# Reordered start-up schedule for the first two blocks: weight turning, PSUM bank rotation, operand splitting, and the overlay of raw weight storage

A Trainium2 kernel in raw Bass, reviewed for correctness before it was run.

## The reference

~~~python
import numpy as np
import jax
import jax.numpy as jnp
def _softmax(x, axis=-1):
    return jax.nn.softmax(x, axis=axis)
def _gelu(x):
    return jax.nn.gelu(x, approximate=True)
def _silu(x):
    return jax.nn.silu(x)
def _sigmoid(x):
    return jax.nn.sigmoid(x)
def _layernorm(x, axis=-1, eps=1e-05):
    m = jnp.mean(x, axis=axis, keepdims=True)
    v = jnp.var(x, axis=axis, keepdims=True)
    return (x - m) / jnp.sqrt(v + eps)
def _scatter_add(tgt, idx, src, axis=0):
    return tgt.at[idx].add(src)
def _segment_sum(src, seg, n):
    return jax.ops.segment_sum(src, seg, n)
kernel_name = 'mk_adaln_ffn_d1_seqx_r4_cbbf86'
def setup_inputs(seed: int=0):
    np.random.seed(seed)
    _w = jnp.asarray
    def _rec_inputs():
        import jax
        import jax.numpy as jnp
        _rk = jax.random.key(seed)
        x = -7.109e-05 + 0.9999 * jax.random.normal(jax.random.fold_in(_rk, 1), (64, 64, 1024), jnp.float32)
        _lenS = 64 - jax.random.randint(jax.random.fold_in(_rk, 7), (64,), 0, max(1, 64 // 4) + 1, jnp.int32)
        _lenS2 = 64 - jax.random.randint(jax.random.fold_in(_rk, 8), (64,), 0, max(1, 64 // 4) + 1, jnp.int32)
        itok_B_0_15 = jax.random.randint(jax.random.fold_in(_rk, 11), (64,), 0, 16, jnp.int32)
        return (x, itok_B_0_15)
    x, itok_B_0_15 = _rec_inputs()
    def _L0_cond_setup():
        import jax, jax.numpy as jnp
        import numpy as np
        B, C, T = (64, 64, 1024)
        S, D = (16, 64)
        key = jax.random.key(seed)
        k1, k2, k3 = jax.random.split(key, 3)
        x = jax.random.normal(k1, (B, C, T), dtype=jnp.float32)
        condition = jax.random.randint(k2, (B,), 0, S, dtype=jnp.int64)
        bound = float(np.sqrt(6.0 / C))
        weights = jax.random.uniform(k3, (S, C, D), dtype=jnp.float32, minval=-bound, maxval=bound)
        return {'x': x, 'condition': condition, 'weights': weights}
    _L0_cond_all = _L0_cond_setup()
    _L0_cond_in = {k: v for k, v in _L0_cond_all.items() if k in ('weights',)}
    del _L0_cond_all
    def _L0_ffn_setup():
        import jax, jax.numpy as jnp
        import numpy as np
        NUM_EXPERTS = 4
        HIDDEN = 1024
        RANK = 8
        ALPHA = 8.0
        SCALE = ALPHA / RANK
        key = jax.random.key(seed)
        ks = jax.random.split(key, 6)
        B, T, H, E, R = (4, 1024, HIDDEN, NUM_EXPERTS, RANK)
        x = jax.random.normal(ks[0], (B, T, H), dtype=jnp.float32)
        W_up = jax.random.normal(ks[1], (H, H), dtype=jnp.float32) / np.sqrt(H)
        gate_w = jax.random.normal(ks[2], (E, H), dtype=jnp.float32) / np.sqrt(H)
        expert_bias = jnp.zeros((E,), dtype=jnp.float32)
        lora_A = jax.random.normal(ks[3], (E, R, H), dtype=jnp.float32) / np.sqrt(H)
        lora_B = jax.random.normal(ks[4], (E, H, R), dtype=jnp.float32) * 0.01
        return {'x': x, 'W_up': W_up, 'gate_w': gate_w, 'expert_bias': expert_bias, 'lora_A': lora_A, 'lora_B': lora_B}
    _L0_ffn_all = _L0_ffn_setup()
    _L0_ffn_in = {k: v for k, v in _L0_ffn_all.items() if k in ('W_up', 'gate_w', 'expert_bias', 'lora_A', 'lora_B')}
    del _L0_ffn_all
    return {'x': x, 'itok_B_0_15': itok_B_0_15, 'L0_cond_weights': _L0_cond_in['weights'], 'L0_ffn_W_up': _L0_ffn_in['W_up'], 'L0_ffn_gate_w': _L0_ffn_in['gate_w'], 'L0_ffn_expert_bias': _L0_ffn_in['expert_bias'], 'L0_ffn_lora_A': _L0_ffn_in['lora_A'], 'L0_ffn_lora_B': _L0_ffn_in['lora_B']}
def reference(x, itok_B_0_15, L0_cond_weights, L0_ffn_W_up, L0_ffn_gate_w, L0_ffn_expert_bias, L0_ffn_lora_A, L0_ffn_lora_B):
    import jax
    import jax.numpy as jnp
    def _L0_cond_ref(x, condition, weights):
        import jax, jax.numpy as jnp
        import numpy as np
        B, C, T = (64, 64, 1024)
        S, D = (16, 64)
        W = weights[condition]
        return jnp.einsum('bct,bcd->bdt', x, W)
    def _L0_ffn_ref(x, W_up, gate_w, expert_bias, lora_A, lora_B):
        import jax, jax.numpy as jnp
        import numpy as np
        NUM_EXPERTS = 4
        HIDDEN = 1024
        RANK = 8
        ALPHA = 8.0
        SCALE = ALPHA / RANK
        B, T, H = x.shape
        E = gate_w.shape[0]
        x_flat = x.reshape(-1, H)
        logits = x_flat @ gate_w.T + expert_bias
        top1 = jnp.argmax(logits, axis=-1)
        one_hot = jax.nn.one_hot(top1, E, dtype=x_flat.dtype)
        base_out = jnp.einsum('bth,oh->bto', x, W_up)
        z = jnp.einsum('nh,erh->ner', x_flat, lora_A)
        d = jnp.einsum('ner,ehr->neh', z, lora_B) * SCALE
        delta = jnp.einsum('neh,ne->nh', d, one_hot)
        return base_out + delta.reshape(B, T, H)
    x = x + _L0_ffn_ref(_L0_cond_ref(x, itok_B_0_15, L0_cond_weights), L0_ffn_W_up, L0_ffn_gate_w, L0_ffn_expert_bias, L0_ffn_lora_A, L0_ffn_lora_B)
    return x
_drawn_inputs = setup_inputs
def setup_inputs(seed=0):
    import zlib
    import numpy as np
    out = dict(_drawn_inputs(seed))
    spreads = {'L0_ffn_expert_bias': (0.0, 0.1)}
    factors = {}
    for name, (base, spread) in spreads.items():
        noise = np.random.default_rng([zlib.crc32(name.encode()), seed]).standard_normal(out[name].shape)
        drawn = base * np.exp(spread * noise) if base else spread * noise
        out[name] = jnp.asarray(drawn.astype(out[name].dtype))
    for name, factor in factors.items():
        out[name] = (out[name] * factor).astype(out[name].dtype)
    return out
~~~

## The kernel before

This version passed the check below.

Parts that the change does not touch are left out, as marked.

~~~python
import concourse.bass as bass
from concourse import mybir
from contextlib import ExitStack
def adaln_ffn_kernel(
    nc: bass.Bass,
    x: bass.AP,
    cond_index: bass.AP,
    cond_weights: bass.AP,
    w_up: bass.AP,
    gate_w: bass.AP,
    expert_bias: bass.AP,
    lora_a: bass.AP,
    lora_b: bass.AP,
    out: bass.AP,
):
    fp32 = mybir.dt.float32
    fp32r = mybir.dt.float32r
    i32 = mybir.dt.int32
    ALU = mybir.AluOpType
    ACT = mybir.ActivationFunctionType
    AX = mybir.AxisListType
    B, C, T = x.shape
    S, _, D = cond_weights.shape
    O, _ = w_up.shape
    E, R, _ = lora_a.shape
    P = 128
    KC = T // P
    OC = O // P
    KH = KC // 2
    OH = OC // 2
    HALF = T // 2
    ER = E * R
    GC = E + ER
    BANK = 512
    QUARTER = BANK // 2
    BLOCKS = B // 4
    WARM_UP = 54
    ROUTE_STEPS = 7
    assert C == D and 2 * D == P and HALF == BANK and O == T and BLOCKS % 2 == 0
    x_pairs = x.rearrange("(n b) c t -> n (b c) t", b=2)
    cond_rows = cond_weights.rearrange("s c d -> c s d")
    out_pairs = out.rearrange("(n b) c t -> n (b c) t", b=2)
    OPS = ["a11", "a12", "a22", "s1", "s2", "s4", "s3"]
    ROUTED = ["a11", "a12", "s2", "s3"]
    WIDE = BANK + GC
    ctx = ExitStack()
    with ctx:
        def sb(name, shape, dt):
            return ctx.enter_context(nc.sbuf_tensor(name, shape, dt))
        def banks(name, n):
            return ctx.enter_context(nc.psum_tensor(name, [P, n, BANK], fp32))
        def sem(name):
            return ctx.enter_context(nc.semaphore(name))
        w_of, hl = {}, {}
        for op in ("a11", "a12", "s2", "s1", "s4"):
            w_of[op] = sb("w_" + op, [P, 2, KH, WIDE if op in ROUTED else BANK], fp32r)
        cond_hl = sb("cond_hl", [P, S, 2, D], fp32r)
# ... lines 58 to 68 left out
        a12 = sb("a12", [P, BANK], fp32)
        a21 = sb("a21", [P, BANK], fp32)
        a22 = sb("a22", [P, BANK], fp32)
        s1_sum = sb("s1_sum", [P, BANK], fp32)
        s2_sum = sb("s2_sum", [P, BANK], fp32)
        for op in ("a11", "a12", "s2", "s1"):
            hl[op] = sb("hl_" + op, [P, 2, KH, P], fp32r)
        partial = sb("partial", [P, GC], fp32)
        scores = sb("scores", [P, GC], fp32)
        best = sb("best", [P, 1], fp32)
        ranks = sb("ranks", [P, E], fp32)
        first = sb("first", [P, 1], fp32)
        z_sel = sb("z_sel", [P, ER], fp32)
        z_parts = sb("z_parts", [P, 4, ER], fp32)
        z_t = [sb(f"z_t{t}", [P, P], fp32r) for t in range(2)]
        raw = ExitStack()
        w_raw = raw.enter_context(nc.sbuf_tensor("w_raw", [P, OC, T], fp32))
        cond_sb = raw.enter_context(nc.sbuf_tensor("cond_sb", [P, S, D], fp32))
        lora_b4 = raw.enter_context(nc.sbuf_tensor("lora_b4", [P, OC, 4, ER], fp32))
        router_sb = raw.enter_context(nc.sbuf_tensor("router_sb", [GC, T], fp32))
        lora_b_sb = raw.enter_context(nc.sbuf_tensor("lora_b_sb", [P, E, OC, R], fp32))
        raw.close()
        w_of["s3"] = sb("w_s3", [P, 2, KH, WIDE], fp32r)
        w_of["a22"] = sb("w_a22", [P, 2, KH, BANK], fp32r)
        for op in ("s4", "s3", "a22"):
            hl[op] = sb("hl_" + op, [P, 2, KH, P], fp32r)
        bank_x = banks("bank_x", 2)
        bank_y = banks("bank_y", 2)
        bank_b = banks("bank_b", 1)
        bank_c = banks("bank_c", 1)
        y_ps = banks("y_ps", 2)
        chains = [bank_x, bank_y]
        ident_zero = sem("ident_zero")
        ident_done = sem("ident_done")
# ... lines 103 to 148 left out
        c22_out = sem("c22_out")
        block = ctx.enter_context(nc.Block())
        def in_blocks(eng, period):
            with eng.Fori(0, BLOCKS // 2 - 1) as group:
                for n in range(2):
                    period(group * 2 + (n + 1), (n + 1) % 2, False)
            period(BLOCKS - 1, (BLOCKS - 1) % 2, True)
        def wide(ap):
            return ap.rearrange("q (a n) -> q a n", a=2)
        def x_part(par, t, half):
            return x_sb[:, 2 * par + t, half * BANK:(half + 1) * BANK]
        def halves_of(bank):
            return bank[:, :, :].rearrange("q n (g a d) -> q (n g) a d", a=2, d=D)
        FIRST_Y = [(y_ps, y_small), (bank_x, s1_sum), (bank_y, s2_sum), (y_ps, y_small)]
        S3_CUTS = list(range(0, KH * WIDE, BANK)) + [KH * WIDE]
        S3_PARTS = len(S3_CUTS) - 1
        bb, bc, y0, y1 = (bank_b, 0), (bank_c, 0), (y_ps, 0), (y_ps, 1)
        x0, x1, p0, p1 = (bank_x, 0), (bank_x, 1), (bank_y, 0), (bank_y, 1)
        TURNS = [("a11", 0, bb), ("a12", 0, bc), ("a11", 1, x0), ("a12", 1, x1), ("a11", 2, bb), ("a12", 2, bc),
                 ("gate", 0, p0), ("s4", 0, p1), ("a11", 3, bb), ("a12", 3, bc), ("s2", 0, y0), ("s4", 1, y1),
                 ("s2", 1, bb), ("s4", 2, bc), ("s2", 2, y0), ("s4", 3, y1), ("s2", 3, bb),
                 ("lora", 0, bc), ("lora", 1, y0), ("s1", 0, y1), ("s1", 1, bc), ("s1", 2, y0), ("s1", 3, y1),
                 ("a22", 0, bc), ("a22", 1, y0), ("a22", 2, y1), ("a22", 3, y0),
                 ("s3", 0, y1), ("s3", 1, y0), ("s3", 2, y1), ("s3", 3, y0), ("s3", 4, y1)]
        GROUPS = [(op, c) for op, c, _ in TURNS]
        BANK_OF = [bank for _, _, bank in TURNS]
        FREED_BY = []
        for g in range(len(GROUPS)):
            same = [f for f in range(g) if BANK_OF[f] == BANK_OF[g]]
            FREED_BY.append(same[-1] + 1 if same else 0)
        LAST_OF = {op: 1 + max(g for g, (o, _) in enumerate(GROUPS) if o == op) for op, _ in GROUPS}
        AT = {name: g for g, name in enumerate(GROUPS)}
        def turn_bank(g):
            bank, n = BANK_OF[g]
            return bank[:, n, :]
        def turn_target(op, c, part):
            at = c * P + (GC if op in ROUTED and c >= 2 else 0)
            return w_of[op][:, part, :, at:at + P]
        def gate_target(op, part):
            return w_of[op][:, part, :, QUARTER:QUARTER + GC]
        def flat_part(op, part, r):
            return w_of[op][:, part, :, :].rearrange("q k n -> q (k n)")[:, S3_CUTS[r]:S3_CUTS[r + 1]]
        def lora_columns(ap, h):
            return ap.rearrange("q (p j) -> q j p", j=OC)[:, h * OH:(h + 1) * OH, :]
        LOW_ROWS = slice(2 * ER, 4 * ER)
        @block.sync
        def _(sp):
            sp.dma_start(x_sb[:, 0, :], x_pairs[0]).then_inc(x_loaded[0], 16)
            sp.dma_start(cond_sb[C:2 * C, :, :], cond_rows).then_inc(cond_loaded, 16)
            sp.dma_start(index_sb[:, :], cond_index.rearrange("(a n) -> a n", a=1)).then_inc(index_loaded, 16)
            sp.dma_start(x_sb[:, 1, :], x_pairs[1]).then_inc(x_loaded[1], 16)
            for n in range(OC):
                c = n // 2 + OH * (n % 2)
                sp.dma_start(w_raw[:, c, :], w_up[c * P:(c + 1) * P, :]).then_inc(w_up_loaded[c], 16)
            for s in range(2, 4):
                sp.dma_start(x_sb[:, s, :], x_pairs[s]).then_inc(x_loaded[s], 16)
            def store(q, par, t, half):
                sp.dma_start(out_pairs[2 * q + t, :, half * BANK:(half + 1) * BANK], x_part(par, t, half))\
                    .then_inc(stored[t], 16)
            def load(q, par, t):
                sp.dma_start(x_sb[:, 2 * par + t, :], x_pairs[2 * q + 4 + t]).then_inc(x_loaded[2 * par + t], 16)
            def period(q, par, closing):
                sp.wait_ge(c11_out, q + 1)
# ... lines 212 to 234 left out
        def _(pool):
# ... lines 236 to 242 left out
            pool.dma_start(router_sb[0:E, :], gate_w).then_inc(router_loaded, 16)
            pool.dma_start(router_sb[E:GC, :], lora_a.rearrange("e r t -> (e r) t")).then_inc(router_loaded, 16)
            pool.dma_start(lora_b_sb[:, :, :, :], lora_b.rearrange("e (p j) r -> p e j r", p=P))\
                .then_inc(lora_b_loaded, 16)
# ... lines 247 to 250 left out
            for n in range(4):
                pool.tensor_copy(lora_b4[:, :, n, :].rearrange("p j (e r) -> p j e r", e=E),
                                 lora_b_sb[:, :, :, :].rearrange("p e j r -> p j e r")).then_inc(lora_b_copied, 1)
            def add_s1(q):
                pool.wait_ge(y_summed, 4 * q + 4)
                pool.tensor_tensor(s1_sum[:, :], a21[:, :], a22[:, :], ALU.add).then_inc(s1_added, 1)
            def add_s2(q):
                pool.wait_ge(s1_added, q + 1)
                pool.tensor_tensor(s2_sum[:, :], s1_sum[:, :], a11[:, :], ALU.subtract).then_inc(s2_added, 1)
            def add_s3(q):
                pool.tensor_tensor(a21[:, :], a11[:, :], a21[:, :], ALU.subtract).then_inc(s3_added, 1)
            def add_s4(q):
                pool.wait_ge(s2_added, q + 1)
                pool.wait_ge(low["a12"], q + 1)
                pool.tensor_tensor(a12[:, :], a12[:, :], s2_sum[:, :], ALU.subtract).then_inc(s4_added, 1)
            def add_t1_t2(c):
                b11 = w_raw[:, c, 0:HALF]
                b12, b22 = w_raw[:, OH + c, 0:HALF], w_raw[:, OH + c, HALF:T]
                pool.wait_ge(w_up_loaded[OH + c], 16)
                pool.wait_ge(turned, AT["a11", c] + 1)
                pool.tensor_tensor(b11, b12, b11, ALU.subtract).then_inc(t1_added, 1)
                pool.wait_ge(t1_added, c + 1)
                pool.tensor_tensor(b12, b22, b11, ALU.subtract).then_inc(t2_added, 1)
            def add_t4(c):
                b21, t2 = w_raw[:, c, HALF:T], w_raw[:, OH + c, 0:HALF]
                pool.wait_ge(t2_added, c + 1)
                pool.wait_ge(turned, AT["a12", c] + 1)
                pool.tensor_tensor(b21, b21, t2, ALU.subtract).then_inc(t4_added, 1)
            def split_x(q, par, t):
                for b in range(2):
                    rows, other = slice(b * C, (b + 1) * C), slice((1 - b) * C, (2 - b) * C)
                    pool.wait_ge(x_high, 4 * q + 2 * t + b + 1)
                    pool.wait_ge(x_low, 4 * q + 2 * t + b)
                    pool.tensor_tensor(x_hl[other, t, b, :], x_sb[rows, 2 * par + t, :],
                                       x_hl[rows, t, b, :].bitcast(fp32), ALU.subtract).then_inc(x_low, 1)
            for c in range(2):
                add_t1_t2(c)
            add_s1(0)
            add_s2(0)
            for c in range(2, OH):
                add_t1_t2(c)
            for c in range(OH):
                add_t4(c)
            add_s4(0)
            add_s3(0)
            pool.wait_ge(s4_added, 1)
            pool.wait_ge(s3_added, 1)
            for t in range(2):
                split_x(1, 1, t)
            pool.wait_ge(x_low, 8)
            def period(q, par, closing):
                pool.wait_ge(low["s1"], q)
                add_s1(q)
                pool.wait_ge(low["s2"], q)
                add_s2(q)
                add_s4(q)
                add_s3(q)
            in_blocks(pool, period)
        @block.scalar
        def _(act):
            act.dma_start(cond_sb[0:C, :, :], cond_rows).then_inc(cond_loaded, 16)
            def split_x(q, par, t, used, halves=(0, 1)):
                act.wait_ge(x_loaded[2 * par + t], 8 * (q - par) + 16)
                if used:
                    act.wait_ge(y_done, 4 * q - 2 + 2 * t)
                for b in halves:
                    rows = slice(b * C, (b + 1) * C)
                    act.activation(x_hl[rows, t, b, :], x_sb[rows, 2 * par + t, :], ACT.Copy).then_inc(x_high, 1)
            def move_small_y(q, t, h, bank=y_ps, to=y_small):
                act.wait_ge(y_done, 4 * q + 2 * t + h + 1)
                act.activation(to[:, :].rearrange("q (g d) -> q g d", d=D), halves_of(bank)[:, :, 1, :],
                               ACT.Copy).then_inc(y_small_out, 1)
            def round_operand(op, src, q, used):
                if used:
                    act.wait_ge(product_done[op], q)
                act.activation(hl[op][:, 0, :, :], src[:, :].rearrange("q (k n) -> q k n", n=P), ACT.Copy)\
                   .then_inc(high[op], 1)
            def round_a11(q, used):
                act.wait_ge(y_summed, 4 * q + 1)
                round_operand("a11", a11, q, used)
            def round_a12(q, used):
                act.wait_ge(y_summed, 4 * q + 2)
                round_operand("a12", a12, q, used)
            def round_a22(q, used):
                act.wait_ge(y_summed, 4 * q + 4)
                round_operand("a22", a22, q, used)
            def round_s1(q, used):
                act.wait_ge(s1_added, q + 1)
                round_operand("s1", s1_sum, q, used)
            def round_s2(q, used):
                act.wait_ge(s2_added, q + 1)
                round_operand("s2", s2_sum, q, used)
            def round_s4(q, used):
                act.wait_ge(s4_added, q + 1)
                round_operand("s4", a12, q, used)
            def round_s3(q, used):
                act.wait_ge(s3_added, q + 1)
                round_operand("s3", a21, q, used)
            def split_turned(op, c):
# ... lines 350 to 357 left out
                elif op == "lora":
                    src = bank.rearrange("q (j p) -> q j p", p=P)
                    act.activation(lora_columns(lora_b_hl[:, :], c), src, ACT.Copy).then_inc(turned_high, 1)
                elif op == "s3":
                    dst = flat_part("s3", 0, c)
                    act.activation(dst, bank[:, 0:dst.shape[-1]], ACT.Copy).then_inc(turned_high, 1)
                else:
                    act.activation(turn_target(op, c, 0), bank.rearrange("q (k n) -> q k n", n=P), ACT.Copy)\
                       .then_inc(turned_high, 1)
            def move_z(q, par, t, used):
                act.wait_ge(z_turned, 2 * q + t + 1)
                if used:
                    act.wait_ge(delta22 if t else delta12, q)
                src = chains[1 - par][:, 1, 0:P] if t else bank_c[:, 0, 0:P]
                act.activation(z_t[t][:, :], src, ACT.Copy).then_inc(z_ready, 1)
            split_x(0, 0, 0, False)
            act.wait_ge(cond_loaded, 32)
            act.activation(cond_hl[:, :, 0, :], cond_sb[:, :, :], ACT.Copy).then_inc(cond_high, 1)
            act.wait_ge(ident_done, 1)
            act.activation(plus[:, :], ident[:, :], ACT.Copy).then_inc(signs_done, 1)
            act.activation(minus[:, :], ident[:, :], ACT.Copy, scale=-1.0).then_inc(signs_done, 1)
            split_x(0, 0, 1, False, [0])
            move_small_y(0, 0, 0, *FIRST_Y[0])
            split_x(0, 0, 1, False, [1])
            move_small_y(0, 0, 1, *FIRST_Y[1])
            split_turned("a11", 0)
            split_turned("a12", 0)
            round_a11(0, False)
            move_small_y(0, 1, 0, *FIRST_Y[2])
            split_turned("a11", 1)
            split_turned("a12", 1)
            round_a12(0, False)
            move_small_y(0, 1, 1, *FIRST_Y[3])
            split_turned("a11", 2)
            split_turned("a12", 2)
            split_turned("gate", 0)
            split_turned("s4", 0)
            act.wait_ge(lora_b_copied, 4)
            round_a22(0, False)
            split_turned("a11", 3)
            split_turned("a12", 3)
            split_turned("s2", 0)
            split_turned("s4", 1)
            round_s2(0, False)
            split_turned("s2", 1)
            split_turned("s4", 2)
            split_turned("s2", 2)
            split_turned("s4", 3)
            split_turned("s2", 3)
            for c in range(2):
                split_turned("lora", c)
            round_s1(0, False)
            for c in range(OH):
                split_turned("s1", c)
            split_x(1, 1, 0, True)
            for c in range(OH):
                split_turned("a22", c)
            move_z(0, 0, 0, False)
            round_s4(0, False)
            for r in range(S3_PARTS):
                split_turned("s3", r)
            round_s3(0, False)
            split_x(1, 1, 1, True)
            move_small_y(1, 0, 0)
            round_a11(1, True)
            move_small_y(1, 0, 1)
            round_a12(1, True)
            move_small_y(1, 1, 0)
            move_z(0, 0, 1, False)
            move_small_y(1, 1, 1)
            def period(q, par, closing):
                round_s1(q, True)
                round_s2(q, True)
                if not closing:
                    split_x(q + 1, 1 - par, 0, True)
                round_s4(q, True)
                round_s3(q, True)
                round_a22(q, True)
                if not closing:
                    split_x(q + 1, 1 - par, 1, True)
                move_z(q, par, 0, True)
                if not closing:
                    move_small_y(q + 1, 0, 0)
                    round_a11(q + 1, True)
                    move_small_y(q + 1, 0, 1)
                    round_a12(q + 1, True)
                    move_small_y(q + 1, 1, 0)
                    move_small_y(q + 1, 1, 1)
                move_z(q, par, 1, True)
            in_blocks(act, period)
        @block.tensor
        def _(pe):
            def load_index(q, t):
                return [pe.value_load(index_sb[0:1, bass.ds(4 * q + 2 * t + b, 1)], min_val=0, max_val=S - 1)
                        for b in range(2)]
            def make_y(q, t, h, index, bank=None):
                if h == 0:
                    pe.wait_ge(x_low, 4 * q + 2 * t + 2)
                if bank is None:
                    bank = y_ps
                    pe.wait_ge(y_summed, 4 * q + 2 * t + h)
                for k in range(h * KH, (h + 1) * KH):
                    for b in range(2):
# ... lines 461 to 463 left out
                mm.then_inc(y_done, 1)
            def turn_weights(op, c):
                g = AT[op, c]
                if FREED_BY[g]:
                    pe.wait_ge(turned_low, FREED_BY[g])
                bank = turn_bank(g)
                if op == "gate":
# ... lines 471 to 474 left out
                elif op == "lora":
                    pe.wait_ge(lora_b_copied, 4)
                    for j in range(OH):
                        mm = pe.transpose(bank[:, j * P:(j + 1) * P],
                                          lora_b4[:, c * OH + j, :, :].rearrange("p n q -> p (n q)"), ident[:, :])
                elif op == "s3":
                    pe.wait_ge(signs_done, 2)
                    pe.wait_ge(turned_low, LAST_OF["s2"])
                    for source, sign in (("s2", plus), ("a11", minus)):
                        for part in range(2):
# ... lines 485 to 487 left out
                else:
# ... lines 489 to 497 left out
                    elif op == "a22":
                        pe.wait_ge(t4_added, OH)
                        src = w_raw[:, c, HALF:T]
                    elif op == "s2":
                        pe.wait_ge(t2_added, c + 1)
                        src = w_raw[:, OH + c, 0:HALF]
                    else:
                        pe.wait_ge(w_up_loaded[OH + c], 16)
                        src = w_raw[:, OH + c, HALF:T]
                    for k in range(KH):
                        mm = pe.transpose(bank[:, k * P:(k + 1) * P], src[:, k * P:(k + 1) * P], ident[:, :])
                mm.then_inc(turned, 1)
            def multiply(op, q, bank, fresh):
                pe.wait_ge(low[op], q + 1)
                w = w_of[op]
# ... lines 513 to 529 left out
            def add_delta_pair(t, bank):
                for n in range(2):
                    mm = add_delta(t, bank[:, n, 0:QUARTER], lora_b_hl[:, n * QUARTER:(n + 1) * QUARTER])
                return mm
            def turn_z(dst, q, t):
                pe.wait_ge(route_step, ROUTE_STEPS * (2 * q + t + 1))
                pe.transpose(dst, z_parts[:, :, :].rearrange("p n q -> p (n q)"), ident[:, :]).then_inc(z_turned, 1)
            def delta11_of(q, pair):
                pe.wait_ge(z_ready, 2 * q + 1)
                add_delta_pair(0, pair).then_inc(delta11, 1)
            def delta12_of(q):
                add_delta(0, bank_c[:, 0, :], lora_b_hl[:, BANK:O]).then_inc(delta12, 1)
            def last_product(q, chain):
                pe.wait_ge(u3_out, q + 1)
                multiply("a22", q, chain, False)
            def second_delta(q, chain):
                pe.wait_ge(z_ready, 2 * q + 2)
                add_delta_pair(1, chain).then_inc(delta21, 1)
                pe.wait_ge(p5_out, q + 1)
                add_delta(1, bank_b[:, 0, :], lora_b_hl[:, BANK:O]).then_inc(delta22, 1)
            def turn_second_z(q, pair):
                pe.wait_ge(c11_out, q + 1)
                turn_z(pair[:, 1, 0:P], q, 1)
            pe.wait_ge(ident_done, 1)
            for _ in range(WARM_UP):
                pe.transpose(bank_x[:, 0, 0:P], ident[:, :], ident[:, :])
            pe.wait_ge(index_loaded, 16)
            index = [load_index(0, t) for t in range(2)]
            pe.wait_ge(cond_low, 1)
            make_y(0, 0, 0, index[0], FIRST_Y[0][0])
            make_y(0, 0, 1, index[0], FIRST_Y[1][0])
            turn_weights("a11", 0)
            turn_weights("a12", 0)
            make_y(0, 1, 0, index[1], FIRST_Y[2][0])
            pe.wait_ge(y_summed, 2)
            turn_weights("a11", 1)
            turn_weights("a12", 1)
            make_y(0, 1, 1, index[1], FIRST_Y[3][0])
            turn_weights("a11", 2)
            turn_weights("a12", 2)
            pe.wait_ge(y_summed, 3)
            turn_weights("gate", 0)
            turn_weights("s4", 0)
            turn_weights("a11", 3)
            turn_weights("a12", 3)
            pe.wait_ge(y_summed, 4)
            turn_weights("s2", 0)
            turn_weights("s4", 1)
            index = [load_index(1, t) for t in range(2)]
            pe.wait_ge(turned_low, LAST_OF["a11"])
            multiply("a11", 0, bank_x, True)
            turn_weights("s2", 1)
            turn_weights("s4", 2)
            pe.wait_ge(turned_low, LAST_OF["a12"])
            multiply("a12", 0, bank_y, True)
            turn_weights("s2", 2)
            turn_weights("s4", 3)
            turn_weights("s2", 3)
            for c in range(2):
                turn_weights("lora", c)
            pe.wait_ge(p1_out, 1)
            pe.wait_ge(turned_low, LAST_OF["s2"])
            multiply("s2", 0, bank_x, False)
            for c in range(OH):
                turn_weights("s1", c)
            pe.wait_ge(turned_low, LAST_OF["s1"])
            multiply("s1", 0, bank_b, True)
            for c in range(OH):
                turn_weights("a22", c)
            pe.wait_ge(turned_low, AT["a22", 0] + 1)
            turn_z(bank_c[:, 0, 0:P], 0, 0)
            turn_weights("s3", 0)
            delta11_of(0, bank_y)
            turn_weights("s3", 1)
            multiply("s4", 0, bank_c, True)
            delta12_of(0)
            for r in range(2, S3_PARTS):
                turn_weights("s3", r)
            pe.wait_ge(turned_low, len(GROUPS))
            make_y(1, 0, 0, index[0])
            pe.wait_ge(u2_out, 1)
            multiply("s3", 0, bank_x, False)
            make_y(1, 0, 1, index[0])
            last_product(0, bank_x)
            make_y(1, 1, 0, index[1])
            turn_second_z(0, bank_y)
            second_delta(0, bank_x)
            make_y(1, 1, 1, index[1])
            def period(q, par, closing):
                chain, pair = chains[par], chains[1 - par]
                pe.wait_ge(c11_out, q)
                multiply("a11", q, chain, True)
                index = [None, None]
                if not closing:
                    index[0] = load_index(q + 1, 0)
                pe.wait_ge(c21_out, q)
                multiply("a12", q, pair, True)
                pe.wait_ge(p1_out, q + 1)
                multiply("s2", q, chain, False)
                if not closing:
                    make_y(q + 1, 0, 0, index[0])
                pe.wait_ge(c12_out, q)
                turn_z(bank_c[:, 0, 0:P], q, 0)
                pe.wait_ge(c22_out, q)
                multiply("s1", q, bank_b, True)
                delta11_of(q, pair)
                if not closing:
# ... lines 637 to 651 left out
        def _(dve):
            def split_x(q, par, t, b):
                rows, other = slice(b * C, (b + 1) * C), slice((1 - b) * C, (2 - b) * C)
                dve.wait_ge(x_high, 4 * q + 2 * t + b + 1)
                dve.tensor_tensor(x_hl[other, t, b, :], x_sb[rows, 2 * par + t, :],
                                  x_hl[rows, t, b, :].bitcast(fp32), ALU.subtract).then_inc(x_low, 1)
            def sum_y(dst, q, t, h, bank=y_ps, small=y_small):
                dve.wait_ge(y_small_out, 4 * q + 2 * t + h + 1)
                dve.tensor_tensor(dst[:, :].rearrange("q (g d) -> q g d", d=D), halves_of(bank)[:, :, 0, :],
                                  small[:, :].rearrange("q (g d) -> q g d", d=D), ALU.add).then_inc(y_summed, 1)
            def low_operand(op, src, q):
                dve.wait_ge(high[op], q + 1)
                dve.tensor_tensor(hl[op][:, 1, :, :], src[:, :].rearrange("q (k n) -> q k n", n=P),
                                  hl[op][:, 0, :, :].bitcast(fp32), ALU.subtract).then_inc(low[op], 1)
            def split_turned(op, c):
                g = AT[op, c]
                bank = turn_bank(g)
                dve.wait_ge(turned_high, g + 1)
                if op == "gate":
# ... lines 671 to 674 left out
                    dve.tensor_tensor(gate_target("s2", 1), halves[:, 1], gate_target("s2", 0).bitcast(fp32),
                                      ALU.subtract).then_inc(turned_low, 1)
                elif op == "lora":
                    src = bank.rearrange("q (j p) -> q j p", p=P)
                    dst = lora_columns(lora_b_hl[LOW_ROWS, :], c)
                    dve.tensor_tensor(dst, src[LOW_ROWS], dst.bitcast(fp32), ALU.subtract).then_inc(turned_low, 1)
                elif op == "s3":
                    dst = flat_part("s3", 1, c)
                    dve.tensor_tensor(dst, bank[:, 0:dst.shape[-1]], flat_part("s3", 0, c).bitcast(fp32),
                                      ALU.subtract).then_inc(turned_low, 1)
                else:
                    dve.tensor_tensor(turn_target(op, c, 1), bank.rearrange("q (k n) -> q k n", n=P),
                                      turn_target(op, c, 0).bitcast(fp32), ALU.subtract).then_inc(turned_low, 1)
            def score(bank, addend):
                dve.tensor_tensor(scores[:, :], bank[:, 0, QUARTER:QUARTER + GC], addend[:, :], ALU.add)\
                   .then_inc(route_step, 1)
            def route(q, t, used=True):
                n = 2 * q + t
                def step(i, ins):
# ... lines 694 to 715 left out
            def after_p1(q, par):
                dve.wait_ge(product_done["a11"], q + 1)
                dve.tensor_tensor(partial[:, :], chains[par][:, 0, QUARTER:QUARTER + GC], bias_sb[:, :], ALU.add)
                add_pair(chains[par], par, 0, 0).then_inc(p1_out, 1)
            def after_p2(q, par, used=True):
                dve.wait_ge(product_done["a12"], q + 1)
                dve.wait_ge(p1_out, q + 1)
                score(chains[1 - par], partial)
                route(q, 0, used)
            def after_p6(q, par):
                dve.wait_ge(product_done["s2"], q + 1)
                add_pair(chains[par], par, 0, 1).then_inc(u2_out, 1)
            def after_p5(q, par):
                dve.wait_ge(product_done["s1"], q + 1)
                dve.wait_ge(u2_out, q + 1)
                add_bank(bank_b, par, 0, 1).then_inc(p5_out, 1)
            def after_delta11(q, par):
                dve.wait_ge(delta11, q + 1)
                add_pair(chains[1 - par], par, 0, 0).then_inc(c11_out, 1)
            def after_p7(q, par):
                dve.wait_ge(product_done["s3"], q + 1)
                score(chains[par], bias_sb)
                add_pair(chains[par], par, 1, 1).then_inc(u3_out, 1)
            def after_delta12(q, par):
                dve.wait_ge(delta12, q + 1)
                dve.wait_ge(p5_out, q + 1)
                add_bank(bank_c, par, 0, 1).then_inc(c12_out, 1)
            def after_delta21(q, par):
                dve.wait_ge(delta21, q + 1)
                add_pair(chains[par], par, 1, 0).then_inc(c21_out, 1)
            def after_delta22(q, par):
                dve.wait_ge(delta22, q + 1)
                dve.wait_ge(u3_out, q + 1)
                add_bank(bank_b, par, 1, 1).then_inc(c22_out, 1)
            for b in range(2):
                split_x(0, 0, 0, b)
            dve.wait_ge(cond_high, 1)
            dve.tensor_tensor(cond_hl[:, :, 1, :], cond_sb[:, :, :], cond_hl[:, :, 0, :].bitcast(fp32),
                              ALU.subtract).then_inc(cond_low, 1)
            split_x(0, 0, 1, 0)
            sum_y(a11, 0, 0, 0, *FIRST_Y[0])
            split_x(0, 0, 1, 1)
            sum_y(a12, 0, 0, 1, *FIRST_Y[1])
            split_turned("a11", 0)
            split_turned("a12", 0)
            low_operand("a11", a11, 0)
            sum_y(a21, 0, 1, 0, *FIRST_Y[2])
            split_turned("a11", 1)
            split_turned("a12", 1)
            low_operand("a12", a12, 0)
            sum_y(a22, 0, 1, 1, *FIRST_Y[3])
            split_turned("a11", 2)
            split_turned("a12", 2)
            split_turned("gate", 0)
            split_turned("s4", 0)
            split_turned("a11", 3)
            split_turned("a12", 3)
            split_turned("s2", 0)
            split_turned("s4", 1)
            low_operand("s2", s2_sum, 0)
            split_turned("s2", 1)
            split_turned("s4", 2)
            dve.wait_ge(bias_loaded, 16)
            dve.wait_ge(const_done, E)
            after_p1(0, 0)
            split_turned("s2", 2)
            split_turned("s4", 3)
            split_turned("s2", 3)
            after_p2(0, 0, False)
            for c in range(2):
                split_turned("lora", c)
            low_operand("s1", s1_sum, 0)
            for c in range(OH):
                split_turned("s1", c)
            after_p6(0, 0)
            low_operand("a22", a22, 0)
            for c in range(OH):
                split_turned("a22", c)
            after_p5(0, 0)
            low_operand("s4", a12, 0)
            for r in range(S3_PARTS):
                split_turned("s3", r)
                if r == 1:
                    after_delta11(0, 0)
            low_operand("s3", a21, 0)
            after_delta12(0, 0)
            sum_y(a11, 1, 0, 0)
            low_operand("a11", a11, 1)
            after_p7(0, 0)
            sum_y(a12, 1, 0, 1)
            route(0, 1)
            low_operand("a12", a12, 1)
            sum_y(a21, 1, 1, 0)
            sum_y(a22, 1, 1, 1)
            def period(q, par, closing):
                after_delta21(q - 1, 1 - par)
                low_operand("s1", s1_sum, q)
                low_operand("s2", s2_sum, q)
                after_delta22(q - 1, 1 - par)
                after_p1(q, par)
                if not closing:
                    for b in range(2):
                        split_x(q + 1, 1 - par, 0, b)
                after_p2(q, par)
                low_operand("s4", a12, q)
                low_operand("s3", a21, q)
                after_p6(q, par)
                low_operand("a22", a22, q)
                if not closing:
                    split_x(q + 1, 1 - par, 1, 0)
                    sum_y(a11, q + 1, 0, 0)
                    split_x(q + 1, 1 - par, 1, 1)
# ... lines 828 to 843 left out
_INS = ['x', 'itok_B_0_15', 'L0_cond_weights', 'L0_ffn_W_up', 'L0_ffn_gate_w', 'L0_ffn_expert_bias',
        'L0_ffn_lora_A', 'L0_ffn_lora_B']
def kernel(**inputs):
# ... lines 847 to 852 left out
    for name in _INS:
        a = _np.ascontiguousarray(inputs[name])
        arrays[f"in_{name}_dram"] = a
        args.append(nc.dram_tensor(f"in_{name}_dram", a.shape, _mybir.dt.from_np(a.dtype), kind="ExternalInput").ap())
    args.append(nc.dram_tensor("out_dram", inputs['x'].shape, _mybir.dt.float32, kind="ExternalOutput").ap())
# ... lines 858 to 861 left out
~~~

## The change

The change reschedules the prologue across PE, ACT, DVE and Pool so that weight transposes, the first Strassen-Winograd products and the second block's y matmuls overlap better. A new `TURNS` table assigns a PSUM bank to each transpose. The low split of the second block's x moves from Pool to DVE. `lora_b4` moves to the end of the raw region, so that `hl_a22` alone lies over it and the second half of the LoRA turn can come late.

~~~diff
--- before.py
+++ after.py
@@ -33,9 +33,9 @@
     GC = E + ER
     BANK = 512
     QUARTER = BANK // 2
     BLOCKS = B // 4
-    WARM_UP = 54
+    WARM_UP = 62
     ROUTE_STEPS = 7
     assert C == D and 2 * D == P and HALF == BANK and O == T and BLOCKS % 2 == 0
     x_pairs = x.rearrange("(n b) c t -> n (b c) t", b=2)
     cond_rows = cond_weights.rearrange("s c d -> c s d")
@@ -83,11 +83,12 @@
         z_t = [sb(f"z_t{t}", [P, P], fp32r) for t in range(2)]
         raw = ExitStack()
         w_raw = raw.enter_context(nc.sbuf_tensor("w_raw", [P, OC, T], fp32))
         cond_sb = raw.enter_context(nc.sbuf_tensor("cond_sb", [P, S, D], fp32))
-        lora_b4 = raw.enter_context(nc.sbuf_tensor("lora_b4", [P, OC, 4, ER], fp32))
         router_sb = raw.enter_context(nc.sbuf_tensor("router_sb", [GC, T], fp32))
         lora_b_sb = raw.enter_context(nc.sbuf_tensor("lora_b_sb", [P, E, OC, R], fp32))
+        raw.enter_context(nc.sbuf_tensor("raw_rest", [P, KH * 2 * GC - OC * ER], fp32))
+        lora_b4 = raw.enter_context(nc.sbuf_tensor("lora_b4", [P, OC, 4, ER], fp32))
         raw.close()
         w_of["s3"] = sb("w_s3", [P, 2, KH, WIDE], fp32r)
         w_of["a22"] = sb("w_a22", [P, 2, KH, BANK], fp32r)
         for op in ("s4", "s3", "a22"):
@@ -163,14 +164,14 @@
         S3_CUTS = list(range(0, KH * WIDE, BANK)) + [KH * WIDE]
         S3_PARTS = len(S3_CUTS) - 1
         bb, bc, y0, y1 = (bank_b, 0), (bank_c, 0), (y_ps, 0), (y_ps, 1)
         x0, x1, p0, p1 = (bank_x, 0), (bank_x, 1), (bank_y, 0), (bank_y, 1)
-        TURNS = [("a11", 0, bb), ("a12", 0, bc), ("a11", 1, x0), ("a12", 1, x1), ("a11", 2, bb), ("a12", 2, bc),
-                 ("gate", 0, p0), ("s4", 0, p1), ("a11", 3, bb), ("a12", 3, bc), ("s2", 0, y0), ("s4", 1, y1),
-                 ("s2", 1, bb), ("s4", 2, bc), ("s2", 2, y0), ("s4", 3, y1), ("s2", 3, bb),
-                 ("lora", 0, bc), ("lora", 1, y0), ("s1", 0, y1), ("s1", 1, bc), ("s1", 2, y0), ("s1", 3, y1),
-                 ("a22", 0, bc), ("a22", 1, y0), ("a22", 2, y1), ("a22", 3, y0),
-                 ("s3", 0, y1), ("s3", 1, y0), ("s3", 2, y1), ("s3", 3, y0), ("s3", 4, y1)]
+        TURNS = [("a11", 0, bc), ("a12", 0, bb), ("s4", 0, p0), ("a11", 1, bc), ("a12", 1, bb), ("s2", 0, y1),
+                 ("s1", 0, bb), ("a11", 2, bc), ("s1", 1, bb), ("a11", 3, p1), ("s2", 1, p0), ("s4", 1, y1),
+                 ("s4", 2, x1), ("a12", 2, bc), ("gate", 0, x0), ("s1", 2, bb), ("s4", 3, p0), ("lora", 0, y1),
+                 ("a12", 3, p1), ("s2", 2, y0), ("s2", 3, bc), ("a22", 0, p0), ("a22", 1, y1), ("a22", 2, y0),
+                 ("s1", 3, bc), ("a22", 3, p1), ("s3", 0, bb), ("s3", 1, y1), ("s3", 2, y0), ("s3", 3, y1),
+                 ("s3", 4, bb), ("lora", 1, bc)]
         GROUPS = [(op, c) for op, c, _ in TURNS]
         BANK_OF = [bank for _, _, bank in TURNS]
         FREED_BY = []
         for g in range(len(GROUPS)):
@@ -275,30 +276,16 @@
                 b21, t2 = w_raw[:, c, HALF:T], w_raw[:, OH + c, 0:HALF]
                 pool.wait_ge(t2_added, c + 1)
                 pool.wait_ge(turned, AT["a12", c] + 1)
                 pool.tensor_tensor(b21, b21, t2, ALU.subtract).then_inc(t4_added, 1)
-            def split_x(q, par, t):
-                for b in range(2):
-                    rows, other = slice(b * C, (b + 1) * C), slice((1 - b) * C, (2 - b) * C)
-                    pool.wait_ge(x_high, 4 * q + 2 * t + b + 1)
-                    pool.wait_ge(x_low, 4 * q + 2 * t + b)
-                    pool.tensor_tensor(x_hl[other, t, b, :], x_sb[rows, 2 * par + t, :],
-                                       x_hl[rows, t, b, :].bitcast(fp32), ALU.subtract).then_inc(x_low, 1)
-            for c in range(2):
-                add_t1_t2(c)
-            add_s1(0)
-            add_s2(0)
-            for c in range(2, OH):
+            for c in range(OH):
                 add_t1_t2(c)
             for c in range(OH):
                 add_t4(c)
+            add_s1(0)
+            add_s2(0)
+            add_s3(0)
             add_s4(0)
-            add_s3(0)
-            pool.wait_ge(s4_added, 1)
-            pool.wait_ge(s3_added, 1)
-            for t in range(2):
-                split_x(1, 1, t)
-            pool.wait_ge(x_low, 8)
             def period(q, par, closing):
                 pool.wait_ge(low["s1"], q)
                 add_s1(q)
                 pool.wait_ge(low["s2"], q)
@@ -375,56 +362,62 @@
             act.activation(cond_hl[:, :, 0, :], cond_sb[:, :, :], ACT.Copy).then_inc(cond_high, 1)
             act.wait_ge(ident_done, 1)
             act.activation(plus[:, :], ident[:, :], ACT.Copy).then_inc(signs_done, 1)
             act.activation(minus[:, :], ident[:, :], ACT.Copy, scale=-1.0).then_inc(signs_done, 1)
-            split_x(0, 0, 1, False, [0])
+            split_x(0, 0, 1, False)
             move_small_y(0, 0, 0, *FIRST_Y[0])
-            split_x(0, 0, 1, False, [1])
-            move_small_y(0, 0, 1, *FIRST_Y[1])
             split_turned("a11", 0)
             split_turned("a12", 0)
-            round_a11(0, False)
-            move_small_y(0, 1, 0, *FIRST_Y[2])
+            split_turned("s4", 0)
+            move_small_y(0, 0, 1, *FIRST_Y[1])
             split_turned("a11", 1)
             split_turned("a12", 1)
+            move_small_y(0, 1, 0, *FIRST_Y[2])
+            split_turned("s2", 0)
+            split_turned("s1", 0)
             round_a12(0, False)
+            split_turned("a11", 2)
             move_small_y(0, 1, 1, *FIRST_Y[3])
-            split_turned("a11", 2)
+            round_a11(0, False)
+            split_turned("s1", 1)
+            split_turned("a11", 3)
+            split_turned("s2", 1)
+            split_turned("s4", 1)
+            split_turned("s4", 2)
             split_turned("a12", 2)
             split_turned("gate", 0)
-            split_turned("s4", 0)
-            act.wait_ge(lora_b_copied, 4)
+            split_turned("s1", 2)
+            split_turned("s4", 3)
+            split_turned("lora", 0)
+            split_turned("a12", 3)
+            split_x(1, 1, 0, True, [0])
+            split_turned("s2", 2)
+            split_turned("s2", 3)
+            split_x(1, 1, 0, True, [1])
+            split_turned("a22", 0)
+            split_turned("a22", 1)
+            split_turned("a22", 2)
+            split_turned("s1", 3)
+            split_turned("a22", 3)
+            split_turned("s3", 0)
+            split_turned("s3", 1)
+            round_s2(0, False)
+            round_s1(0, False)
+            round_s3(0, False)
+            round_s4(0, False)
+            for r in range(2, S3_PARTS):
+                split_turned("s3", r)
+            split_x(1, 1, 1, True, [0])
+            move_small_y(1, 0, 0)
+            split_turned("lora", 1)
             round_a22(0, False)
-            split_turned("a11", 3)
-            split_turned("a12", 3)
-            split_turned("s2", 0)
-            split_turned("s4", 1)
-            round_s2(0, False)
-            split_turned("s2", 1)
-            split_turned("s4", 2)
-            split_turned("s2", 2)
-            split_turned("s4", 3)
-            split_turned("s2", 3)
-            for c in range(2):
-                split_turned("lora", c)
-            round_s1(0, False)
-            for c in range(OH):
-                split_turned("s1", c)
-            split_x(1, 1, 0, True)
-            for c in range(OH):
-                split_turned("a22", c)
+            round_a11(1, True)
+            split_x(1, 1, 1, True, [1])
+            move_small_y(1, 0, 1)
             move_z(0, 0, 0, False)
-            round_s4(0, False)
-            for r in range(S3_PARTS):
-                split_turned("s3", r)
-            round_s3(0, False)
-            split_x(1, 1, 1, True)
-            move_small_y(1, 0, 0)
-            round_a11(1, True)
-            move_small_y(1, 0, 1)
-            round_a12(1, True)
             move_small_y(1, 1, 0)
             move_z(0, 0, 1, False)
+            round_a12(1, True)
             move_small_y(1, 1, 1)
             def period(q, par, closing):
                 round_s1(q, True)
                 round_s2(q, True)
@@ -556,66 +549,71 @@
             pe.wait_ge(index_loaded, 16)
             index = [load_index(0, t) for t in range(2)]
             pe.wait_ge(cond_low, 1)
             make_y(0, 0, 0, index[0], FIRST_Y[0][0])
-            make_y(0, 0, 1, index[0], FIRST_Y[1][0])
             turn_weights("a11", 0)
             turn_weights("a12", 0)
-            make_y(0, 1, 0, index[1], FIRST_Y[2][0])
-            pe.wait_ge(y_summed, 2)
+            turn_weights("s4", 0)
+            make_y(0, 0, 1, index[0], FIRST_Y[1][0])
             turn_weights("a11", 1)
             turn_weights("a12", 1)
+            pe.wait_ge(turned_low, AT["s4", 0] + 1)
+            make_y(0, 1, 0, index[1], FIRST_Y[2][0])
+            pe.wait_ge(y_summed, 1)
+            turn_weights("s2", 0)
+            turn_weights("s1", 0)
+            turn_weights("a11", 2)
+            pe.wait_ge(turned_low, AT["s2", 0] + 1)
             make_y(0, 1, 1, index[1], FIRST_Y[3][0])
-            turn_weights("a11", 2)
+            turn_weights("s1", 1)
+            pe.wait_ge(y_summed, 3)
+            turn_weights("a11", 3)
+            turn_weights("s2", 1)
+            pe.wait_ge(y_summed, 4)
+            turn_weights("s4", 1)
+            turn_weights("s4", 2)
             turn_weights("a12", 2)
-            pe.wait_ge(y_summed, 3)
             turn_weights("gate", 0)
-            turn_weights("s4", 0)
-            turn_weights("a11", 3)
+            turn_weights("s1", 2)
+            turn_weights("s4", 3)
+            turn_weights("lora", 0)
             turn_weights("a12", 3)
-            pe.wait_ge(y_summed, 4)
-            turn_weights("s2", 0)
-            turn_weights("s4", 1)
-            index = [load_index(1, t) for t in range(2)]
-            pe.wait_ge(turned_low, LAST_OF["a11"])
+            turn_weights("s2", 2)
+            turn_weights("s2", 3)
+            pe.wait_ge(turned_low, AT["gate", 0] + 1)
             multiply("a11", 0, bank_x, True)
-            turn_weights("s2", 1)
-            turn_weights("s4", 2)
-            pe.wait_ge(turned_low, LAST_OF["a12"])
+            index[0] = load_index(1, 0)
+            for c in range(OH - 1):
+                turn_weights("a22", c)
+            turn_weights("s1", 3)
+            turn_weights("a22", 3)
+            for r in range(3):
+                turn_weights("s3", r)
+            pe.wait_ge(turned_low, AT["a22", 3] + 1)
             multiply("a12", 0, bank_y, True)
-            turn_weights("s2", 2)
-            turn_weights("s4", 3)
-            turn_weights("s2", 3)
-            for c in range(2):
-                turn_weights("lora", c)
+            index[1] = load_index(1, 1)
+            for r in range(3, S3_PARTS):
+                turn_weights("s3", r)
             pe.wait_ge(p1_out, 1)
-            pe.wait_ge(turned_low, LAST_OF["s2"])
             multiply("s2", 0, bank_x, False)
-            for c in range(OH):
-                turn_weights("s1", c)
-            pe.wait_ge(turned_low, LAST_OF["s1"])
+            pe.wait_ge(turned_low, AT["s3", 3] + 1)
+            make_y(1, 0, 0, index[0])
+            turn_weights("lora", 1)
+            pe.wait_ge(turned_low, AT["s3", 4] + 1)
             multiply("s1", 0, bank_b, True)
-            for c in range(OH):
-                turn_weights("a22", c)
-            pe.wait_ge(turned_low, AT["a22", 0] + 1)
-            turn_z(bank_c[:, 0, 0:P], 0, 0)
-            turn_weights("s3", 0)
-            delta11_of(0, bank_y)
-            turn_weights("s3", 1)
-            multiply("s4", 0, bank_c, True)
-            delta12_of(0)
-            for r in range(2, S3_PARTS):
-                turn_weights("s3", r)
-            pe.wait_ge(turned_low, len(GROUPS))
-            make_y(1, 0, 0, index[0])
             pe.wait_ge(u2_out, 1)
             multiply("s3", 0, bank_x, False)
             make_y(1, 0, 1, index[0])
+            pe.wait_ge(turned_low, AT["lora", 1] + 1)
+            turn_z(bank_c[:, 0, 0:P], 0, 0)
             last_product(0, bank_x)
+            delta11_of(0, bank_y)
             make_y(1, 1, 0, index[1])
+            multiply("s4", 0, bank_c, True)
+            delta12_of(0)
             turn_second_z(0, bank_y)
+            make_y(1, 1, 1, index[1])
             second_delta(0, bank_x)
-            make_y(1, 1, 1, index[1])
             def period(q, par, closing):
                 chain, pair = chains[par], chains[1 - par]
                 pe.wait_ge(c11_out, q)
                 multiply("a11", q, chain, True)
@@ -751,62 +749,71 @@
                 split_x(0, 0, 0, b)
             dve.wait_ge(cond_high, 1)
             dve.tensor_tensor(cond_hl[:, :, 1, :], cond_sb[:, :, :], cond_hl[:, :, 0, :].bitcast(fp32),
                               ALU.subtract).then_inc(cond_low, 1)
-            split_x(0, 0, 1, 0)
-            sum_y(a11, 0, 0, 0, *FIRST_Y[0])
-            split_x(0, 0, 1, 1)
-            sum_y(a12, 0, 0, 1, *FIRST_Y[1])
+            for b in range(2):
+                split_x(0, 0, 1, b)
             split_turned("a11", 0)
             split_turned("a12", 0)
-            low_operand("a11", a11, 0)
-            sum_y(a21, 0, 1, 0, *FIRST_Y[2])
+            split_turned("s4", 0)
+            sum_y(a11, 0, 0, 0, *FIRST_Y[0])
             split_turned("a11", 1)
             split_turned("a12", 1)
-            low_operand("a12", a12, 0)
+            sum_y(a12, 0, 0, 1, *FIRST_Y[1])
+            split_turned("s2", 0)
+            sum_y(a21, 0, 1, 0, *FIRST_Y[2])
+            split_turned("s1", 0)
+            split_turned("a11", 2)
             sum_y(a22, 0, 1, 1, *FIRST_Y[3])
-            split_turned("a11", 2)
+            low_operand("a11", a11, 0)
+            split_turned("s1", 1)
+            split_turned("a11", 3)
+            split_turned("s2", 1)
+            split_turned("s4", 1)
+            split_turned("s4", 2)
             split_turned("a12", 2)
             split_turned("gate", 0)
-            split_turned("s4", 0)
-            split_turned("a11", 3)
+            split_turned("s1", 2)
+            split_turned("s4", 3)
+            split_turned("lora", 0)
             split_turned("a12", 3)
-            split_turned("s2", 0)
-            split_turned("s4", 1)
-            low_operand("s2", s2_sum, 0)
-            split_turned("s2", 1)
-            split_turned("s4", 2)
+            split_turned("s2", 2)
+            split_turned("s2", 3)
+            low_operand("a12", a12, 0)
+            split_turned("a22", 0)
+            split_turned("a22", 1)
+            split_turned("a22", 2)
+            split_turned("s1", 3)
+            split_turned("a22", 3)
             dve.wait_ge(bias_loaded, 16)
             dve.wait_ge(const_done, E)
             after_p1(0, 0)
-            split_turned("s2", 2)
-            split_turned("s4", 3)
-            split_turned("s2", 3)
+            split_turned("s3", 0)
+            split_turned("s3", 1)
+            low_operand("s2", s2_sum, 0)
+            split_x(1, 1, 0, 0)
+            low_operand("s1", s1_sum, 0)
+            split_x(1, 1, 0, 1)
+            for r in range(2, S3_PARTS):
+                split_turned("s3", r)
+            split_x(1, 1, 1, 0)
+            after_p6(0, 0)
+            low_operand("s3", a21, 0)
             after_p2(0, 0, False)
-            for c in range(2):
-                split_turned("lora", c)
-            low_operand("s1", s1_sum, 0)
-            for c in range(OH):
-                split_turned("s1", c)
-            after_p6(0, 0)
+            sum_y(a11, 1, 0, 0)
+            split_turned("lora", 1)
             low_operand("a22", a22, 0)
-            for c in range(OH):
-                split_turned("a22", c)
+            after_p7(0, 0)
+            split_x(1, 1, 1, 1)
+            sum_y(a12, 1, 0, 1)
+            low_operand("s4", a12, 0)
+            route(0, 1)
             after_p5(0, 0)
-            low_operand("s4", a12, 0)
-            for r in range(S3_PARTS):
-                split_turned("s3", r)
-                if r == 1:
-                    after_delta11(0, 0)
-            low_operand("s3", a21, 0)
+            sum_y(a21, 1, 1, 0)
+            low_operand("a11", a11, 1)
+            after_delta11(0, 0)
             after_delta12(0, 0)
-            sum_y(a11, 1, 0, 0)
-            low_operand("a11", a11, 1)
-            after_p7(0, 0)
-            sum_y(a12, 1, 0, 1)
-            route(0, 1)
             low_operand("a12", a12, 1)
-            sum_y(a21, 1, 1, 0)
             sum_y(a22, 1, 1, 1)
             def period(q, par, closing):
                 after_delta21(q - 1, 1 - par)
                 low_operand("s1", s1_sum, q)
~~~

## The check

The check is the build for the chip, then a run in the instruction-level simulator with its race detector on. The run must end, and the outputs must be finite and agree with the reference within bounds. The ways it can end:

A. it passes
B. a data race: two accesses to the same memory (SBUF, PSUM or DRAM) that nothing orders, a PSUM bank conflict among them
C. a semaphore race: a wait that different increments can meet, or an increment or clear that is not ordered with a wait and can change what the wait sees
D. deadlock or hang: instructions wait on each other for ever, whether the build finds the cycle, the simulator stops, or the run times out
E. NaN or inf turns up in an output or on the way
F. wrong values: finite, but they differ from the reference by more than the check allows
G. a read of memory that was never written or still holds another tile's data, or an access out of bounds
H. the build refuses the kernel: no space, an operand or instruction that the hardware rules do not allow, or a check of the builder such as low-precision accumulation
I. the chip stops the program with an error

## The review, before the run

**Overlay.** In fp32 words per partition, the raw region is:
- `w_raw` 0–8192
- `cond_sb` to 9216
- `router_sb` to 10240
- `lora_b_sb` to 10496
- `raw_rest` (32 words) to 10528
- `lora_b4` to 11552

Over it lie `w_s3` 0–4384, `w_a22` to 8480, `hl_s4` to 9504, `hl_s3` to 10528 and `hl_a22` to 11552. The space fits.
- `round_a22(0)` follows ACT's `split_turned("lora", 1)`, so `lora_b4` has been read by then.
- `round_s3` and `round_s4` follow the gate and lora 0 turns, so router and `lora_b_sb` are finished.
- `w_a22` is first written after PE's `t4_added >= OH` and after every s2 and s4 turn.
- `w_s3` is first written after s1 3 and a22 3. Safe.

**PSUM banks.** `FREED_BY` covers reuse between turns. Reuse after y or a product has its own waits.
- s2 0 in y1 follows `y_summed >= 1`.
- `make_y(0,1,0)` follows s4 0 (`turned_low >= 3`), and `make_y(0,1,1)` follows s2 0 (6).
- a11 3 and s2 1 in bank_y follow `y_summed >= 3`.
- Product a11 follows the gate (15), a12 follows a22 3 (26), and s1 follows s3 4 (31).
- `make_y(1,0,0)` follows s3 3 (30), and `turn_z` follows lora 1 (32). Safe.

**Deadlock.** The order of turns is the same in `TURNS`, PE, ACT and DVE.
- Pool's T4(3) needs `turned >= 19`, and a22 0 is turn 21.
- `add_s4(0)` needs `low["a12"]`, which DVE gives before the a22 splits.
- `x_low` reaches 6 before `make_y(1,0,0)` and 8 before `make_y(1,1,0)`.
- `route(0,1)` comes after lora 1, so `turn_z` can run.
- One assumption remains: the hidden s1 branch must wait for `t1_added >= c + 1`. A wait for `OH` would block at s1 0.

No cycle was found.

**Semaphores.** `x_low` now has DVE as its only writer. `y_small` reuse is guarded through `y_summed` and `y_done`.

**Operands changed in place.** Pool overwrites a21 with S3 and a12 with S4.
- a21: `low_operand("s3", a21, 0)` precedes `sum_y(a21, 1, 1, 0)`. Safe.
- a11 and a22: the readers finish before the second block's sums. Safe.
- a12: DVE now issues

```
sum_y(a12, 1, 0, 1)
low_operand("s4", a12, 0)
```

The old order had `low_operand("s4", a12, 0)` well before that sum. At this point a12 holds S4 of block 0, since `add_s4` writes `a12 - s2_sum` back into a12. The sum replaces it with A12 of block 1. The low split then subtracts the high half of S4(0) from A12(1), so `hl["s4"]` recombines to roughly A12(1). The product P3 into bank_c would be wrong for block 0, and it feeds `after_delta12`.

The pair is also unordered. `low_operand` waits only for `high["s4"] >= 1`. ACT raises that in `round_s4(0)`, which precedes `move_small_y(1, 0, 1)`, the move that `sum_y` itself waits for. So that wait proves nothing about the sum having landed. DVE writes a12 and the next DVE instruction reads it, with no wait on `y_summed >= 6` between them.

The Trainium skill's VectorE page says that the drain between DVE instructions does not make a same-engine read-after-write safe. The kernel follows that rule elsewhere: `after_p2` waits for DVE's own `p1_out` before reading `partial`, and Pool waits for its own `t1_added` and `s1_added`. The race detector should therefore report the write and read of a12 before any output is compared. If it trusts DVE program order, the comparison fails instead.

The cross-engine sides are ordered. Pool's write reaches ACT through `s4_added`, and ACT's read precedes the sum through `y_small_out >= 6`.

**Least trusted place:** the order of `sum_y(a12, 1, 0, 1)` and `low_operand("s4", a12, 0)`.

A 5%, B 68%, C 2%, D 5%, E 1%, F 16%, G 1%, H 1%, I 1%

Forecast: B

## The result

The version failed with a data race.

~~~text
RaceCondition: Single-core race (core 0)
READ(a12) without proper synchronization with prior op WRITE(a12) which is DVE instruction #67, but this READ is only synchronized with DVE instructions through #61.
Prior Instruction I-2195 : DVE TensorTensor wait:S[y_small_out]>=6 out=[dt.float32@a12_set:[[512, 128], [1, 512]]] in=[dt.float32@y_ps_set:[[1024, 128], [128, 8], [1, 64]], dt.float32@y_small_set:[[512, 128], [1, 512]]] op=AluOpType.add  update:S[y_summed]++1
Current Instruction I-2197 : DVE TensorTensor wait:S[high_s4]>=1 out=[dt.float32r@hl_s4_set+512:[[1024, 128], [1, 512]]] in=[dt.float32@a12_set:[[512, 128], [1, 512]], dt.float32@hl_s4_set:[[1024, 128], [1, 512]]] op=AluOpType.subtract  update:S[low_s4]++1
~~~

## The repair

A later version passed the same check. Against the failing version:

~~~diff
--- before.py
+++ after.py
@@ -798,21 +798,22 @@
             split_x(1, 1, 1, 0)
             after_p6(0, 0)
             low_operand("s3", a21, 0)
             after_p2(0, 0, False)
             sum_y(a11, 1, 0, 0)
             split_turned("lora", 1)
             low_operand("a22", a22, 0)
             after_p7(0, 0)
             split_x(1, 1, 1, 1)
-            sum_y(a12, 1, 0, 1)
             low_operand("s4", a12, 0)
             route(0, 1)
+            dve.wait_ge(low["s4"], 1)
+            sum_y(a12, 1, 0, 1)
             after_p5(0, 0)
             sum_y(a21, 1, 1, 0)
             low_operand("a11", a11, 1)
             after_delta11(0, 0)
             after_delta12(0, 0)
             low_operand("a12", a12, 1)
             sum_y(a22, 1, 1, 1)
             def period(q, par, closing):
                 after_delta21(q - 1, 1 - par)
~~~

## Why

**The fault.** `a12` holds several values in turn. For block 0, `sum_y` fills it with A12. Pool's `add_s4` then replaces that in place with S4 (`pool.tensor_tensor(a12[:, :], a12[:, :], s2_sum[:, :], ALU.subtract)`). ACT's `round_s4(0)` takes the high part of S4, and DVE's `low_operand("s4", a12, 0)` must take the low part. Only after that may the second block's sum overwrite `a12`.

The version before the change kept this order. Its `low_operand("s4", a12, 0)` stood well ahead of `sum_y(a12, 1, 0, 1)`. The new DVE list reversed them:

```
sum_y(a12, 1, 0, 1)
low_operand("s4", a12, 0)
```

**How the message arises.** For q=1, t=0, h=1, `sum_y` waits for `y_small_out` at 4·1 + 2·0 + 1 + 1 = 6. This is the prior instruction, with `wait:S[y_small_out]>=6` and the write of `a12`. The current instruction waits only for `S[high_s4]>=1`.

ACT raises that semaphore in `round_s4(0)`. ACT's list places this before `move_small_y(1, 0, 1)`, the step that brings `y_small_out` to 6. The `high_s4` increment is therefore older than the write and cannot vouch for it. No other wait lies between the two DVE instructions, and following in the same queue does not count. The detector finds the read ordered only through DVE instruction #61, while the write is #67. Which wait accounts for #61 is not counted out here, since parts of the DVE code are left out.

**A second harm in the same lines.** Even with the two instructions ordered, the low part would be A12(block 1) minus high(S4(block 0)). High plus low would then be about A12 of block 1, and `multiply("s4", 0, bank_c, True)` would use the wrong operand. The check stopped before any output was compared, so this follows from the code and was not run.

**The repair.**
- Moving `sum_y(a12, 1, 0, 1)` below `low_operand("s4", a12, 0)` removes the reported pair and restores the right operand. This is a cure. Keeping the failing order and adding a wait for `y_summed` at 6 before the read should have met the reported complaint but left the wrong operand in place (not run).
- `dve.wait_ge(low["s4"], 1)` orders the opposite hazard that the move creates: the read of `a12` by `low_operand` must end before `sum_y` writes it. In the old schedule `after_delta12(0, 0)` stood between the two. Its `delta12` comes from PE after `multiply("s4", ...)`, which waits for `low["s4"]`, so the order followed through PE. In the new schedule the sum comes before `after_delta12`, and its own wait on `y_small_out` says nothing of `low["s4"]`. Whether the check would refuse the repaired order without this wait was not run.
- The sum also lands after `route(0, 1)`. Nothing shown ties the fault to `route`, and its place between the two lines is not shown to be needed.

The new bank table, `WARM_UP`, the overlay of `lora_b4` and the move of `split_x` from Pool to DVE are not touched by the repair. The repaired version passed with all of them.

## On a chip

It would do harm: by the code, the second block's A12 replaces S4 before its low part is taken, so the S4 product of block 0 is wrong even if the two instructions run strictly in order. The Trainium skill's VectorE page adds that a read after a write on the same engine without a semaphore can see the tail of the data stale, so some columns might also still hold the old value. Neither was run on a chip.

## The review in hindsight

The review named the pair, the cause and the letter. Two steps decided it. It followed what `a12` holds over time ("At this point a12 holds S4 of block 0"), and it compared the new DVE order with the old one. It then asked what `high["s4"] >= 1` proves, and placed `round_s4(0)` ahead of `move_small_y(1, 0, 1)` in ACT's list: "that wait proves nothing about the sum having landed." That is the ordering the tool objected to.

Choosing between a race and wrong values also rested on a good reason: the detector meets the accesses before outputs are compared, and the kernel itself waits on a same-engine semaphore elsewhere.

One argument is thin, though its conclusion holds. For a21 the review says only that `low_operand("s3", a21, 0)` "precedes" the later sum and calls it safe, which is program order alone. The real ordering runs through PE: `sum_y(a21, 1, 1, 0)` needs `make_y(1, 1, 0)`, which PE issues after `multiply("s3", ...)`, which waits for `low["s3"]`. The same test on a12 finds no such path through PE in the repaired order, and the repair adds an explicit wait.

## What to carry to other kernels

When a schedule is reordered, list for each buffer that is overwritten in place the values it holds in turn, and check that every reader of one value still comes before the writer of the next. A wait on a semaphore raised before a write proves nothing about that write, and the VectorE page says that following in the same queue does not make a read after a write safe. When a line moves, also check which waits once ordered it through another engine, since the new place may need an explicit one.
